# A change to a kernel

A Trainium2 kernel in Tile for eight cores. Each change is traced through the code before it is run; then its result is given, and at the end why.

## The inputs

From the reference program:

~~~python
kernel_name = 'mk_adaln_d1_jaxref_r4_500914'
~~~

The reference program's inputs, by name, type and shape, before any split over the cores:

~~~text
L0_attn_x: bfloat16 [4, 1024, 256]
L0_attn_norm_w: bfloat16 [256]
L0_attn_norm_b: bfloat16 [256]
L0_attn_in_proj_w: bfloat16 [256, 1024]
L0_attn_conv_w: bfloat16 [512, 4]
L0_attn_conv_b: bfloat16 [512]
L0_attn_x_proj_w: bfloat16 [512, 160]
L0_attn_dt_proj_w: bfloat16 [128, 512]
L0_attn_dt_proj_b: bfloat16 [512]
L0_attn_A_log: bfloat16 [512, 16]
L0_attn_D_param: bfloat16 [512]
L0_attn_out_proj_w: bfloat16 [512, 256]
L0_ffn_Wp1: bfloat16 [256, 128]
L0_ffn_bp1: bfloat16 [128]
L0_ffn_Wp2: bfloat16 [128, 8]
L0_ffn_bp2: bfloat16 [8]
L0_ffn_W1: bfloat16 [8, 256, 512]
L0_ffn_b1: bfloat16 [8, 512]
L0_ffn_W2: bfloat16 [8, 512, 256]
L0_ffn_b2: bfloat16 [8, 256]
L0_ffn_Wo: bfloat16 [256, 256]
L0_ffn_bo: bfloat16 [256]
L0_c: bfloat16 [4, 256]
L0_wmod: bfloat16 [256, 1536]
~~~

## The kernel

This version passes the check below. Parts that the changes do not touch are left out, as marked.

~~~python
import concourse.bass as bass
import concourse.tile as tile
from concourse import mybir
from concourse.libnrt import (
    PhysicalAddress,
    get_dma_mask_from_physical,
    logical_to_physical_core_id,
)
BF = mybir.dt.bfloat16
F32 = mybir.dt.float32
U32 = mybir.dt.uint32
ALU = mybir.AluOpType
AF = mybir.ActivationFunctionType
ET = mybir.EngineType
L = 1024
NS = 16
# ... lines 17 to 32 left out
def kernel(tc, ins, outs):
    nc = tc.nc
    out = outs[0]
    I = {k[3:]: v[tuple(slice(None) for _ in v.shape)] for k, v in ins.items()}
    pid = nc.partition_id()
    j = pid % 2
    from contextlib import ExitStack
    es = ExitStack()
    with es:
        cst = es.enter_context(tc.sbuf_pool(name="cst", bufs=1))
        dram = es.enter_context(
            tc.tile_pool(name="dram", bufs=1, space=bass.MemoryType.DRAM)
        )
        def T(shape, dt, name, pool=None):
            return (pool or cst).tile(shape, dt, name=name)
        yr = [T([128, 528], BF, "yr%d" % t) for t in range(2)]
        every = T([128, 7, 4, 256], BF, "every")
        xrv = [T([128, 512], BF, "xrv%d" % g) for g in range(2)]
        brv = [T([32, 512], BF, "brv%d" % g) for g in range(2)]
        xsn = [T([128, 512], BF, "xsn%d" % g) for g in range(2)]
        bsn = [T([32, 512], BF, "bsn%d" % g) for g in range(2)]
        cc = es.enter_context(
            tc.collective(
                replica_groups=[list(range(8))],
                shared_outs=[every[:], yr[0][:], yr[1][:]]
                + [a[:] for a in xrv]
                + [a[:] for a in brv],
                sems=8,
            )
        )
        sem_y = cc.sems[0:2]
        sem_x = cc.sems[2:4]
        sem_g = cc.sems[4:8]
        scp = es.enter_context(tc.sbuf_pool(name="scanc", bufs=1))
        sp = es.enter_context(tc.sbuf_pool(name="scan", bufs=3))
        head = tc.sbuf_pool(name="head", bufs=1)
        hp = head.__enter__()
        psw = es.enter_context(tc.psum_pool(name="psw", bufs=2))
        psh_cm = tc.psum_pool(name="psh", bufs=4)
        psh = psh_cm.__enter__()
        x_all = T([128, 8, 256], BF, "x_all")
        xsrc = I["attn_x"][0].rearrange("(t p) c -> p t c", p=128)
        cT = T([128, 2], BF, "cT", hp)
        nc.scalar.dma_start(out=cT[:], in_=I["c"][0].rearrange("(k p) -> p k", p=128))
        for a, b in ((0, 2), (2, 4), (4, 8)):
            nc.sync.dma_start(out=x_all[:, a:b, :], in_=xsrc[:, a:b, :])
# ... lines 79 to 90 stand in the diff
            .rearrange("o k -> (o k)")
            .unsqueeze(0)
            .to_broadcast([128, 1024]),
        )
        nc.sync.dma_start(out=wmod[:, :, 512:1536], in_=wmv[:, :, 512:1536])
        ident = T([128, 128], BF, "ident")
        nc.gpsimd.memset(ident[:], 1.0)
        nc.gpsimd.affine_select(
            out=ident[:],
            in_=ident[:],
            compare_op=ALU.is_equal,
            fill=0.0,
            base=0,
            pattern=[[-1, 128]],
            channel_multiplier=1,
        )
        mhalf = T([128, 8], F32, "mhalf")
        nc.gpsimd.memset(mhalf[:], -0.5)
        nw = T([128, 2], BF, "nw", hp)
        nb = T([128, 2], BF, "nb", hp)
        nc.gpsimd.dma_start(
            out=nw[:], in_=I["attn_norm_w"].rearrange("(k p) -> p k", p=128)
        )
        nc.gpsimd.dma_start(
            out=nb[:], in_=I["attn_norm_b"].rearrange("(k p) -> p k", p=128)
        )
        alog = T([128, 2, NS], BF, "alog", hp)
        nc.gpsimd.dma_start(
            out=alog[:], in_=I["attn_A_log"].rearrange("(k p) n -> p k n", p=128)
        )
        cb = T([128, 2], BF, "cb", hp)
        nc.gpsimd.dma_start(
            out=cb[:],
            in_=I["attn_conv_b"][bass.ds(j * 256, 256)].rearrange("(t p) -> p t", p=128),
        )
        xw = T([128, 2, 160], BF, "xw", hp)
        nc.sync.dma_start(
            out=xw[:],
            in_=I["attn_x_proj_w"][bass.ds(j * 256, 256), :].rearrange(
# ... lines 130 to 149 stand in the diff
                out=ow[:, 2 * h : 2 * h + 2, :],
                in_=owv[bass.ds(off, 256), :].rearrange("(t p) k -> p t k", p=128),
            )
        wp1 = T([128, 2, 128], BF, "wp1")
        nc.sync.dma_start(
            out=wp1[:], in_=I["ffn_Wp1"].rearrange("(k p) n -> p k n", p=128)
        )
        bp1 = T([128, 1], BF, "bp1")
        nc.sync.dma_start(out=bp1[:], in_=I["ffn_bp1"].rearrange("(p o) -> p o", o=1))
        wp2 = T([128, 8], BF, "wp2")
        nc.sync.dma_start(out=wp2[:], in_=I["ffn_Wp2"])
        bp2 = T([1, 8], BF, "bp2")
        nc.sync.dma_start(out=bp2[:], in_=I["ffn_bp2"].rearrange("(o e) -> o e", o=1))
        b1r = T([8, 512], BF, "b1r")
        nc.sync.dma_start(out=b1r[:], in_=I["ffn_b1"])
        b2r = T([8, 256], BF, "b2r")
        nc.sync.dma_start(out=b2r[:], in_=I["ffn_b2"])
        wo = T([128, 2, 256], BF, "wo")
        nc.sync.dma_start(
            out=wo[:], in_=I["ffn_Wo"].rearrange("(k p) n -> p k n", p=128)
        )
        bo = T([1, 256], BF, "bo")
        nc.sync.dma_start(out=bo[:], in_=I["ffn_bo"].rearrange("(o e) -> o e", o=1))
        one1 = T([1, 128], BF, "one1")
        nc.vector.memset(one1[:], 1.0)
        one1f = T([1, 1], F32, "one1f")
        nc.vector.memset(one1f[:], 1.0)
        epsc = T([128, 1], F32, "epsc")
        nc.vector.memset(epsc[:], 1e-5)
        onec = T([128, 1], F32, "onec")
# ... lines 180 to 248 stand in the diff
        nmr = T([128, 8], F32, "nmr", hp)
# ... lines 250 to 338 stand in the diff
        delta = T([128, 2, L], BF, "delta")
# ... lines 340 to 345 stand in the diff
            for k in range(2):
                pt = psw.tile([128, 512], BF, name="w")
                for t in range(4):
                    nc.tensor.transpose(
                        pt[:, 128 * t : 128 * t + 128],
# ... lines 351 to 391 stand in the diff
            for t in range(2):
# ... lines 393 to 405 stand in the diff
                for dst, src in ((xrv[g], xsn[g]), (brv[g], bsn[g])):
                    cc.remote_dma(
                        dst[:], src[:], remote_sem=sem_x[g], pid=pa.pnc,
                        routing_id=pa.rid, dma_engine_mask=mask,
                    )
                cc.wait_inc(
                    sem_x[g], 2 * bin(mask).count("1"), acquire=[xrv[g][:], brv[g][:]]
                )
# ... lines 414 to 421 stand in the diff
            for b in range(4):
                nc.tensor.transpose(
                    pbl[:, b, :],
# ... lines 425 to 440 stand in the diff
                du[:], delta[:, t, GS(g)], u[:, t, GS(g)], op=ALU.mult
            )
            pt = psw.tile([128, 512], BF, name="w")
            for b in range(4):
                nc.tensor.transpose(
                    pt[:, 128 * b : 128 * b + 128],
                    du[:, 128 * b : 128 * b + 128],
                    ident[:],
                )
# ... lines 450 to 456 stand in the diff
            nc.gpsimd.affine_select(
                out=diagB[:, n, 4 * g : 4 * g + 4, :],
                in_=Bl[:, 4 * g : 4 * g + 4, n : n + 1].to_broadcast([128, 4, 128]),
                compare_op=ALU.is_equal,
                fill=0.0,
                base=0,
                pattern=[[0, 4], [-1, 128]],
# ... lines 464 to 470 stand in the diff
        gb3 = T([128, 256], F32, "gb3")
        wog = T([128, 2, 256], BF, "wog")
        wp1f = T([128, 2, 128], F32, "wp1f")
        wp1a = T([128, 2, 128], F32, "wp1a")
        zeps = T([1, 2], F32, "zeps")
        nc.gpsimd.memset(zeps[:, 0:1], 0.0)
        nc.gpsimd.memset(zeps[:, 1:2], 1e-5)
        one1ff = T([1, 128], F32, "one1ff")
        nc.gpsimd.memset(one1ff[:], 1.0)
        wp2f = T([128, 8], F32, "wp2f")
        bp1f = T([128, 1], F32, "bp1f")
        bp2f = T([1, 8], F32, "bp2f")
# ... lines 483 to 501 stand in the diff
            nc.scalar.copy(out=bp1f[:], in_=bp1[:])
            nc.scalar.copy(out=bp2f[:], in_=bp2[:])
            for k in range(2):
                nc.scalar.activation(
                    wp1a[:, k, :], wp1[:, k, :], AF.Identity, scale=a2T[:, k : k + 1]
                )
            pcm = psw.tile([128, 128], F32, name="w")
            for k in range(2):
                nc.tensor.matmul(
                    pcm[:], onesm[:], wp1a[:, k, :], start=(k == 0), stop=(k == 1)
                )
            nc.vector.tensor_tensor(
                wp1a[:], wp1a[:], pcm[:].unsqueeze(1).to_broadcast([128, 2, 128]),
                op=ALU.subtract,
            )
            pb1 = psw.tile([128, 1], F32, name="w")
            for k in range(2):
                nc.tensor.matmul(
                    pb1[:], wp1f[:, k, :], sbT[:, k : k + 1], start=(k == 0), stop=(k == 1)
                )
            nc.vector.tensor_tensor(bp1f[:], bp1f[:], pb1[:], op=ALU.add)
        def pre3():
            nc.gpsimd.tensor_tensor(
                wog[:], wo[:], gb3[:].unsqueeze(1).to_broadcast([128, 2, 256]), op=ALU.mult
            )
            ptb = psw.tile([128, 6, 8], BF, name="w")
            for f in range(4):
                nc.tensor.transpose(
                    ptb[:, f, :], b1r[:, 128 * f : 128 * f + 128], ident[0:8, 0:8]
                )
            for f in range(2):
                nc.tensor.transpose(
                    ptb[:, 4 + f, :], b2r[:, 128 * f : 128 * f + 128], ident[0:8, 0:8]
                )
            nc.scalar.copy(out=b1T[:].rearrange("p e f -> p f e"), in_=ptb[:, 0:4, :])
            nc.scalar.copy(out=b2T[:].rearrange("p e f -> p f e"), in_=ptb[:, 4:6, :])
        def pre4():
            pbo = psw.tile([128, 256], F32, name="w")
            nc.tensor.matmul(pbo[:], one1[:], bo[:], start=True, stop=True)
            bob = T([128, 256], F32, "bob")
# ... lines 542 to 600 stand in the diff
        psy_cm = tc.psum_pool(name="psy", bufs=1, reuse_waits="tile")
        psy = psy_cm.__enter__()
        psb_cm = tc.psum_pool(name="psb", bufs=2, reuse_waits="tile")
        psb = psb_cm.__enter__()
        w1 = T([128, 8, 2, 512], BF, "w1", late)
        nc.sync.dma_start(
            out=w1[:], in_=I["ffn_W1"].rearrange("e (k p) f -> p e k f", p=128)
        )
        w2 = T([128, 8, 4, 256], BF, "w2", late)
        nc.sync.dma_start(
            out=w2[:], in_=I["ffn_W2"].rearrange("e (k p) f -> p e k f", p=128)
        )
        ygo = [T([128, 512], BF, "ygo%d" % t) for t in range(2)]
        ygs = [T([128, 528], BF, "ygs%d" % t) for t in range(2)]
        def lhs(dt, sl):
            return ygo[dt][:, sl] if dt < 2 else yr[dt - 2][:, sl]
        def lhs_last(dt):
            return (ygs[dt] if dt < 2 else yr[dt - 2])[:, 527:528]
        def po_acc(dt, first=False, last=False):
            for i in range(4):
                nc.tensor.matmul(
                    po[i // 2][:, i % 2, :],
                    lhs(dt, slice(128 * i, 128 * i + 128)),
                    owg[:, dt, :],
                    start=False,
                    stop=last and i % 2 == 1,
                )
        def po_init():
            for h in range(2):
                p = psw.tile([128, 2, 256], F32, name="w")
                po.append(p)
                for i in range(2):
                    nc.tensor.matmul(
                        p[:, i, :], ident[:], x_all[:, bass.ds(j * 4 + (2 * h + i), 1), :],
# ... lines 635 to 641 stand in the diff
                r = arm.logical % 8
                pa, mask = _peer(arm, r ^ 1)
                cc.remote_dma(
                    yr[t][:], ygs[t][:], remote_sem=sem_y[t], pid=pa.pnc,
                    routing_id=pa.rid, dma_engine_mask=mask,
                )
                cc.wait_inc(sem_y[t], bin(mask).count("1"), acquire=[yr[t][:]])
        ms_cm = tc.manual_schedule(
            engines={ET.Pool, ET.PE, ET.DVE, ET.Activation}
        )
        ms_cm.__enter__()
        LAG = 4
        DVE_N = (2, 6, 11, 25, 31)
        pys = [None, None]
        mms = {}
        def acc(s):
            t, n = divmod(s, NS)
            if n == 0:
                py = psy.tile([128, L], F32, name="py")
                pys[t] = py
                for g in range(2):
                    nc.tensor.matmul(
                        py[:, GS(g)], diagD[:, t, :], u[:, t, GS(g)], start=True, stop=False
                    )
            py = pys[t]
            for g in range(2):
                nc.tensor.matmul(
                    py[:, GS(g)], ident[:], mms[s][:, GS(g)],
                    start=False, stop=(n == NS - 1),
                )
        def gate(t):
            py = pys[t]
            nc.vector.tensor_tensor(
                ygs[t][:, 0:512],
                py[:, bass.ds(512 - j * 512, 512)],
                sres[:, t, bass.ds(512 - j * 512, 512)],
                op=ALU.mult,
            )
            nc.vector.tensor_tensor(
                ygs[t][:, 512:528], py[:, 1008:1024], sres[:, t, 1008:1024], op=ALU.mult
            )
            nc.vector.tensor_tensor(
                ygo[t][:],
                py[:, bass.ds(j * 512, 512)],
                sres[:, t, bass.ds(j * 512, 512)],
# ... lines 687 to 708 stand in the diff
                po_acc(0)
            if s == 21 + LAG:
                po_acc(2)
        for s in range(2 * NS):
            t, n = divmod(s, NS)
            dA = sp.tile([128, L], F32, name="dA")
            nc.scalar.activation(
                dA[:], delta[:, t, :], AF.Exp, scale=negA[:, t, n : n + 1]
            )
            last_dA = dA
            pbu = psb.tile([128, L], F32, name="pbu")
            for blk in range(8):
                nc.tensor.matmul(
                    pbu[:, 128 * blk : 128 * blk + 128],
                    duT[:, blk, 128 * t : 128 * t + 128],
                    diagB[:, n, blk, :],
                    start=True,
                    stop=True,
                )
            if s >= LAG:
                acc(s - LAG)
            hooks(s)
            hh = sp.tile([128, L], BF, name="hh", bufs=4)
            nc.vector.tensor_tensor_scan(
                out=hh[:],
                data0=dA[:],
                data1=pbu[:],
                initial=0.0,
                op0=ALU.mult,
                op1=ALU.add,
            )
            mm = sp.tile([128, L], BF, name="mm", bufs=5)
            mms[s] = mm
            eng = nc.vector if s in DVE_N else nc.gpsimd
            eng.tensor_tensor(mm[:], hh[:], crep[:, n, :], op=ALU.mult)
            if t == 0 and n + 3 < NS:
                diag(n + 3, 1)
            if s == 17 + LAG:
                exchange(0)
        for s in range(2 * NS - LAG, 2 * NS):
            acc(s)
        gate(1)
        exchange(1)
        ms_cm.__exit__(None, None, None)
        psb_cm.__exit__(None, None, None)
# ... lines 754 to 757 left out
        mt_cm = tc.manual_schedule(
            engines={ET.Pool, ET.PE, ET.DVE, ET.Activation}
        )
        mt_cm.__enter__()
        V = nc.vector
# ... lines 763 to 779 left out
        def warm2(n):
            w = ps2.tile([128, 512], F32, name="pF", bufs=3)
            for _ in range(n):
                nc.tensor.matmul(w[:], ident[:], u[:, 0, 0:512], start=True, stop=True)
# ... lines 784 to 786 left out
        for dt in (-2, -1, 0, 2, 1, 3):
            for k in range(2):
                ks = slice(128 * k, 128 * k + 128)
                if dt < 0:
                    l_ = x_all[:, 7, ks] if dt == -2 else gahl[:, ks]
                    r_ = ident[:, 127:128]
                else:
                    l_ = owg[:, dt, ks]
# ... lines 795 to 800 left out
        V.tensor_copy(out=xs_[:, :, 0], in_=plc[:])
        V.tensor_tensor(xs_[:, :, 1], xs_[:, :, 0], xs_[:, :, 0], op=ALU.mult)
# ... lines 803 to 812 left out
        def bn(i):
            V.bn_stats(out=st3[:, i, :], in_=po[i // 2][:, i % 2, :])
        def aggr(h):
            for i in (2 * h, 2 * h + 1):
                V.bn_aggr(out=mv3[:, i, :], in_=st3[:, i, :])
            hs = slice(2 * h, 2 * h + 2)
            V.tensor_scalar(rs3[:, hs], mv3[:, hs, 1], 1e-5, None, op0=ALU.add)
            nc.gpsimd.tensor_tensor(rs3[:, hs], rs3[:, hs], mhalf[:, hs], op=ALU.pow)
        def nmr3(h):
            hs = slice(2 * h, 2 * h + 2)
            V.scalar_tensor_tensor(
                nm3[:, hs], mv3[:, hs, 0], -1.0, rs3[:, hs], op0=ALU.mult, op1=ALU.mult
            )
        def nt_dve(i):
            V.tensor_scalar(
                nt[:, i, :], po[i // 2][:, i % 2, :], mv3[:, i, 0:1], rs3[:, i : i + 1],
                op0=ALU.subtract, op1=ALU.mult,
            )
        def nt_act(i):
            nc.scalar.activation(
                nt[:, i, :], po[i // 2][:, i % 2, :], AF.Identity,
                bias=nm3[:, i : i + 1], scale=rs3[:, i : i + 1],
            )
        def tr(h):
            p2 = ps2.tile([128, 2, 256], BF, name="pT", bufs=2)
            for i in range(2):
                for k in range(2):
                    nc.tensor.transpose(
                        p2[:, k, 128 * i : 128 * i + 128],
                        nt[:, 2 * h + i, 128 * k : 128 * k + 128],
                        ident[:],
                    )
            return p2
        def h2_evac(h, p2):
            tk = slice(256 * h, 256 * h + 256)
            V.tensor_scalar(
                h2T[:, 0, tk], p2[:, 0, :], a2T[:, 0:1], sbT[:, 0:1],
                op0=ALU.mult, op1=ALU.add,
            )
            nc.scalar.activation(
                h2T[:, 1, tk], p2[:, 1, :], AF.Identity, bias=sbT[:, 1:2], scale=a2T[:, 1:2]
            )
        def base_part(h):
            hs = slice(2 * h, 2 * h + 2)
            bv = base[:, hs, :]
            nc.gpsimd.tensor_tensor(
                bv, nt[:, hs, :], gba2[:].unsqueeze(1).to_broadcast([128, 2, 256]), op=ALU.mult
            )
            nc.gpsimd.tensor_tensor(
                bv, bv, bgs[:].unsqueeze(1).to_broadcast([128, 2, 256]), op=ALU.add
            )
        def base_add(h):
            bv = base[:, 2 * h : 2 * h + 2, :]
            V.tensor_tensor(bv, bv, po[h][:], op=ALU.add)
        bn(0)
        bn(1)
        V.tensor_copy(out=ms[:], in_=rt[:, 0:2])
        V.scalar_tensor_tensor(
            vr[:], ms[:, 0:1], ms[:, 0:1], ms[:, 1:2], op0=ALU.mult, op1=ALU.subtract
        )
        V.tensor_scalar(vr[:], vr[:], -1.0, 1e-5, op0=ALU.mult, op1=ALU.max)
        nc.gpsimd.tensor_tensor(vr[:], vr[:], mhalf[:, 0:1], op=ALU.pow)
# ... lines 875 to 879 left out
        nc.scalar.activation(gr[:], rt[:, 2:3], AF.Gelu, bias=bp1f[:], scale=vr[:])
# ... lines 881 to 886 left out
        V.tensor_copy(out=lg[:], in_=rt[0:1, 8:16])
        V.max(out=mx[:], in_=lg[:])
        V.max_index(out=ix[:], in_max=mx[:], in_values=lg[:])
# ... lines 890 to 901 left out
        def w1_part(h, f):
            tk = slice(256 * h, 256 * h + 256)
            pf = ps2.tile([128, 256], F32, name="pF", bufs=3)
            for k in range(2):
                nc.tensor.matmul(
                    pf[:],
                    w1[:, bass.ds(e_pe, 1), k, 128 * f : 128 * f + 128],
# ... lines 909 to 912 left out
            nc.scalar.activation(
                aT[:, f, tk], pf[:], AF.Gelu, bias=b1T[:, bass.ds(e_act, 1), f]
            )
        def w2_part(h):
            tk = slice(256 * h, 256 * h + 256)
            pq = ps2.tile([128, 2, 256], F32, name="pT", bufs=2)
            for f in range(4):
                for q in range(2):
                    nc.tensor.matmul(
                        pq[:, q, :],
                        w2[:, bass.ds(e_pe, 1), f, 128 * q : 128 * q + 128],
# ... lines 924 to 927 left out
            nc.scalar.activation(
                rT[:, 0, tk], pq[:, 0, :], AF.Identity, bias=b2T[:, bass.ds(e_act, 1), 0]
            )
            V.tensor_scalar(
                rT[:, 1, tk], pq[:, 1, :], b2T[:, bass.ds(e_dve, 1), 1], None, op0=ALU.add
            )
        ov = out.rearrange("b (s i p) c -> p (b s) i c", s=2, p=128)
        def gather(i):
            for arm in tc.SwitchCoreId([ET.Pool, ET.SP]):
# ... lines 937 to 956 left out
        def fin_part(h):
            for i in (2 * h, 2 * h + 1):
# ... lines 959 to 967 left out
                V.tensor_tensor(fin[i][:], pfin[:], base[:, i, :], op=ALU.add)
# ... lines 969 to 984 left out
~~~

## The check

Each version is built for the chip and then run in the instruction-level simulator with its race detector on. The run must end, and the outputs must be finite and agree with the reference within bounds. A version can fail by a data race, a semaphore race, a deadlock, NaN or inf, wrong values, a read of memory that it has not written, or a refusal by the build. The simulator fills memory that was never written with NaN and refuses most reads of bytes that still belong to an earlier tile. Tile gives a tile its slot at its first write; tiles of one tag take their slots in the order in which the code first writes them, while other ready work may be reordered; a deadlock over slots is found when the kernel is built.

## Change 1, to the kernel above

~~~diff
--- before.py
+++ after.py
@@ -79,12 +79,13 @@
         wmod = T([128, 2, 1536], BF, "wmod", hp)
         wmv = I["wmod"].rearrange("(k p) n -> p k n", p=128)
         nc.scalar.dma_start(out=wmod[:, :, 0:512], in_=wmv[:, :, 0:512])
-        in_w = T([128, 2, 512], BF, "in_w", hp)
+        in_w = T([128, 2, 256], BF, "in_w", hp)
+        in_wr = T([128, 2, 256], BF, "in_wr")
         iw = I["attn_in_proj_w"].rearrange("(k p) n -> p k n", p=128)
         cwr = T([128, 1024], BF, "cwr", hp)
         cwv = I["attn_conv_w"]
         HO = ((0, j * 256), (1, 256 - j * 256))
-        nc.sync.dma_start(out=in_w[:, :, 0:256], in_=iw[:, :, bass.ds(j * 256, 256)])
+        nc.sync.dma_start(out=in_w[:], in_=iw[:, :, bass.ds(j * 256, 256)])
         nc.sync.dma_start(
             out=cwr[:],
             in_=cwv[bass.ds(j * 256, 256), :]
@@ -130,20 +131,20 @@
                 "(t p) k -> p t k", p=128
             ),
         )
-        dtw = T([128, 256], BF, "dtw", hp)
+        dtw = T([128, 256], BF, "dtw")
         nc.sync.dma_start(out=dtw[:], in_=I["attn_dt_proj_w"])
         dtb = T([128, 2], BF, "dtb", hp)
         nc.sync.dma_start(
             out=dtb[:], in_=I["attn_dt_proj_b"].rearrange("(k p) -> p k", p=128)
         )
         nc.sync.dma_start(
-            out=in_w[:, :, 256:512], in_=iw[:, :, bass.ds(j * 256 + 512, 256)]
+            out=in_wr[:], in_=iw[:, :, bass.ds(j * 256 + 512, 256)]
         )
         dpar = T([128, 2], BF, "dpar", hp)
         nc.sync.dma_start(
             out=dpar[:], in_=I["attn_D_param"].rearrange("(k p) -> p k", p=128)
         )
-        ow = T([128, 4, 256], BF, "ow")
+        ow = T([128, 4, 256], BF, "ow", hp)
         owv = I["attn_out_proj_w"]
         for h, off in HO:
             nc.sync.dma_start(
@@ -180,69 +181,20 @@
         nc.vector.memset(onec[:], 1.0)
         onesm = T([128, 128], F32, "onesm")
         nc.gpsimd.memset(onesm[:], 1.0 / 256.0)
-        hnT = T([128, 2, 4 + L], BF, "hnT", hp)
+        hnT = T([128, 2, 4 + L], BF, "hnT")
         nc.vector.memset(hnT[:, :, 0:4], 0.0)
         csr = T([128, 2, 128], BF, "csr", hp)
-        with tc.manual_schedule(engines={ET.Activation}):
-            nc.scalar.activation(
-                csr[:], cT[:].unsqueeze(2).to_broadcast([128, 2, 128]), AF.Silu
-            )
-            nc.scalar.preload_act_table_set("natural_log_exp_and_others")
         a1 = T([128, 256], BF, "a1", hp)
         sa = T([128, 256], BF, "sa", hp)
-        def mod_mm(q):
-            pm = psw.tile([128, 512], F32, name="w")
-            for k in range(2):
-                nc.tensor.matmul(
-                    pm[:],
-                    csr[:, k, :],
-                    wmod[:, k, 512 * q : 512 * q + 512],
-                    start=(k == 0),
-                    stop=(k == 1),
-                )
-            return pm
-        pm = mod_mm(0)
-        def warmup(n):
-            warm = psh.tile([128, 512], F32, name="px")
-            for _ in range(n):
-                nc.tensor.matmul(
-                    warm[:], csr[:, 0, :], wmod[:, 0, 0:512], start=True, stop=True
-                )
-        warmup(6)
-        nc.vector.tensor_copy(out=sa[:], in_=pm[:, 0:256])
-        nc.vector.tensor_scalar(a1[:], pm[:, 256:512], 1.0, None, op0=ALU.add)
-        negA = T([128, 2, NS], F32, "negA")
-        nc.scalar.activation(negA[:], alog[:], AF.Exp)
-        nc.vector.tensor_scalar(negA[:], negA[:], -1.0, None, op0=ALU.mult)
-        ga = T([128, 256], F32, "ga")
-        gb = T([128, 256], F32, "gb")
+        ga = T([128, 256], F32, "ga", hp)
+        gb = T([128, 256], F32, "gb", hp)
         a2r = T([128, 256], F32, "a2r", hp)
         sbr = T([128, 256], F32, "sbr", hp)
         gtmp = T([128, 256], F32, "gtmp", hp)
         graw = T([128, 2, 256], F32, "graw", hp)
-        pm = mod_mm(1)
-        nc.scalar.copy(out=graw[:, 0, :], in_=pm[:, 0:256])
-        nc.scalar.copy(out=sbr[:], in_=pm[:, 256:512])
-        pm = mod_mm(2)
-        nc.scalar.activation(a2r[:], pm[:, 0:256], AF.Identity, bias=onec[:])
-        nc.scalar.copy(out=graw[:, 1, :], in_=pm[:, 256:512])
-        pcol = psw.tile([128, 2, 2], F32, name="w")
-        for q, base_c in ((0, 768), (1, 1024)):
-            for kc in range(2):
-                for k in range(2):
-                    c0 = base_c + 128 * kc
-                    nc.tensor.matmul(
-                        pcol[:, q, kc : kc + 1],
-                        wmod[:, k, c0 : c0 + 128],
-                        csr[:, k, 0:1],
-                        start=(k == 0),
-                        stop=(k == 1),
-                    )
         sbT = T([128, 2], F32, "sbT")
         a2T = T([128, 2], F32, "a2T")
-        nc.vector.tensor_copy(out=sbT[:], in_=pcol[:, 0, :])
-        nc.vector.tensor_scalar(a2T[:], pcol[:, 1, :], 1.0, None, op0=ALU.add)
-        warmup(14)
+        negA = T([128, 2, NS], F32, "negA")
         st = T([128, 8, 6], F32, "st", hp)
         mv = T([128, 8, 2], F32, "mv", hp)
         rs = T([128, 8], F32, "rs", hp)
@@ -250,89 +202,17 @@
         st2 = T([128, 8, 6], F32, "st2", hp)
         mv2 = T([128, 8, 2], F32, "mv2", hp)
         rs2 = T([128, 8], F32, "rs2", hp)
-        h_all = T([128, 8, 256], BF, "h_all")
+        nmr2 = T([128, 8], F32, "nmr2", hp)
+        h_all = T([128, 8, 256], BF, "h_all", hp)
         hn = T([128, 8, 256], BF, "hn", hp)
-        def ln_stats(src, st, mv, rs, ts):
-            a, b = ts[0], ts[-1] + 1
-            for t in ts:
-                nc.vector.bn_stats(out=st[:, t, :], in_=src(t))
-            for t in ts:
-                nc.vector.bn_aggr(out=mv[:, t, :], in_=st[:, t, :])
-            nc.vector.tensor_scalar(rs[:, a:b], mv[:, a:b, 1], 1e-5, None, op0=ALU.add)
-            nc.gpsimd.tensor_tensor(rs[:, a:b], rs[:, a:b], mhalf[:, a:b], op=ALU.pow)
-        def ln_stats_act(src, st, mv, rs, ts):
-            a, b = ts[0], ts[-1] + 1
-            for t in ts:
-                nc.vector.bn_stats(out=st[:, t, :], in_=src(t))
-            for t in ts:
-                nc.vector.bn_aggr(out=mv[:, t, :], in_=st[:, t, :])
-            nc.scalar.activation(rs[:, a:b], mv[:, a:b, 1], AF.Ln, bias=epsc[:])
-            nc.scalar.activation(rs[:, a:b], rs[:, a:b], AF.Exp, scale=-0.5)
-        G = [list(range(0, 4)), list(range(4, 8))]
-        def ts_dve(dst, src, mv, rs, t):
-            nc.vector.tensor_scalar(
-                dst[:, t, :],
-                src[:, t, :],
-                mv[:, t, 0:1],
-                rs[:, t : t + 1],
-                op0=ALU.subtract,
-                op1=ALU.mult,
-            )
-        def modul(g):
-            hv = h_all[:, 4 * g : 4 * g + 4, :]
-            nc.vector.tensor_tensor(
-                hv, hv, a1[:].unsqueeze(1).to_broadcast([128, 4, 256]), op=ALU.mult
-            )
-            nc.vector.tensor_tensor(
-                hv, hv, sa[:].unsqueeze(1).to_broadcast([128, 4, 256]), op=ALU.add
-            )
-        ln_stats_act(lambda t: x_all[:, t, :], st, mv, rs, G[0])
-        for t in G[0]:
-            ts_dve(h_all, x_all, mv, rs, t)
-        modul(0)
-        ln_stats_act(lambda t: h_all[:, t, :], st2, mv2, rs2, G[0])
-        for t in G[0]:
-            ts_dve(hn, h_all, mv2, rs2, t)
-        ln_stats_act(lambda t: x_all[:, t, :], st, mv, rs, G[1])
-        nc.vector.scalar_tensor_tensor(
-            nmr[:, 4:8], mv[:, 4:8, 0], -1.0, rs[:, 4:8], op0=ALU.mult, op1=ALU.mult
-        )
-        for t in G[1]:
-            nc.scalar.activation(
-                h_all[:, t, :],
-                x_all[:, t, :],
-                AF.Identity,
-                bias=nmr[:, t : t + 1],
-                scale=rs[:, t : t + 1],
-            )
-        modul(1)
-        ln_stats_act(lambda t: h_all[:, t, :], st2, mv2, rs2, G[1])
-        for t in G[1]:
-            ts_dve(hn, h_all, mv2, rs2, t)
         Wf = T([128, 4, 2, 256], BF, "Wf", hp)
-        for t in range(2):
-            osl = slice(128 * t, 128 * t + 128)
-            cwt = cwr[:, 512 * t : 512 * t + 512].rearrange("p (o k) -> p k o", k=4)
-            for k in range(2):
-                nc.gpsimd.tensor_tensor(
-                    Wf[:, :, k, osl],
-                    in_w[:, k, osl].unsqueeze(1).to_broadcast([128, 4, 128]),
-                    cwt,
-                    op=ALU.mult,
-                )
         nwf = T([128, 2], F32, "nwf", hp)
         nbf = T([128, 2], F32, "nbf", hp)
         cbf = T([128, 2], F32, "cbf", hp)
-        dtbf = T([128, 2], F32, "dtbf", hp)
+        dtbf = T([128, 2], F32, "dtbf")
         dparf = T([128, 2], F32, "dparf", hp)
-        nc.vector.tensor_copy(out=nwf[:], in_=nw[:])
-        nc.vector.tensor_copy(out=nbf[:], in_=nb[:])
-        nc.vector.tensor_copy(out=cbf[:], in_=cb[:])
-        nc.vector.tensor_copy(out=dtbf[:], in_=dtb[:])
-        nc.vector.tensor_copy(out=dparf[:], in_=dpar[:])
         u = T([128, 2, L], BF, "u")
         sres = T([128, 2, L], BF, "sres")
-        drT = T([128, L], BF, "drT", hp)
         BCT = T([32, L], BF, "BCT", hp)
         Bl = T([128, 8, NS], BF, "Bl")
         cdram = dram.tile([16, L], BF, name="cdram")
@@ -340,6 +220,70 @@
         duT = T([128, 8, 256], BF, "duT")
         crep = T([128, NS, L], BF, "crep", scp)
         diagB = T([128, NS, 8, 128], BF, "diagB", scp)
+        diagD = T([128, 2, 128], BF, "diagD")
+        V = nc.vector
+        def mod_mm(q):
+            pm = psw.tile([128, 512], F32, name="w")
+            for k in range(2):
+                nc.tensor.matmul(
+                    pm[:],
+                    csr[:, k, :],
+                    wmod[:, k, 512 * q : 512 * q + 512],
+                    start=(k == 0),
+                    stop=(k == 1),
+                )
+            return pm
+        def warmup(n):
+            warm = psh.tile([128, 512], F32, name="px")
+            for _ in range(n):
+                nc.tensor.matmul(
+                    warm[:], csr[:, 0, :], wmod[:, 0, 0:512], start=True, stop=True
+                )
+        def bn_head(src, st, t):
+            V.bn_stats(out=st[:, t, :], in_=src[:, t, :])
+        def ag_head(st, mv, ts):
+            for t in ts:
+                V.bn_aggr(out=mv[:, t, :], in_=st[:, t, :])
+        def rstd_head(mv, rs, g):
+            gs = slice(4 * g, 4 * g + 4)
+            nc.scalar.activation(rs[:, gs], mv[:, gs, 1], AF.Ln, bias=epsc[:])
+            nc.scalar.activation(rs[:, gs], rs[:, gs], AF.Exp, scale=-0.5)
+        def nmr_head(mv, rs, nm, g):
+            gs = slice(4 * g, 4 * g + 4)
+            V.scalar_tensor_tensor(
+                nm[:, gs], mv[:, gs, 0], -1.0, rs[:, gs], op0=ALU.mult, op1=ALU.mult
+            )
+        def ts_on(eng, dst, src, mv, rs, t):
+            eng.tensor_scalar(
+                dst[:, t, :],
+                src[:, t, :],
+                mv[:, t, 0:1],
+                rs[:, t : t + 1],
+                op0=ALU.subtract,
+                op1=ALU.mult,
+            )
+        def ts_act(dst, src, nm, rs, t):
+            nc.scalar.activation(
+                dst[:, t, :], src[:, t, :], AF.Identity,
+                bias=nm[:, t : t + 1], scale=rs[:, t : t + 1],
+            )
+        def modul(g):
+            hv = h_all[:, 4 * g : 4 * g + 4, :]
+            V.tensor_tensor(
+                hv, hv, a1[:].unsqueeze(1).to_broadcast([128, 4, 256]), op=ALU.mult
+            )
+            V.tensor_tensor(
+                hv, hv, sa[:].unsqueeze(1).to_broadcast([128, 4, 256]), op=ALU.add
+            )
+        def conv_fold(t, k):
+            osl = slice(128 * t, 128 * t + 128)
+            cwt = cwr[:, 512 * t : 512 * t + 512].rearrange("p (o k) -> p k o", k=4)
+            nc.gpsimd.tensor_tensor(
+                Wf[:, :, k, osl],
+                in_w[:, k, osl].unsqueeze(1).to_broadcast([128, 4, 128]),
+                cwt,
+                op=ALU.mult,
+            )
         def GS(g):
             return slice(512 * g, 512 * g + 512)
         def transposes(g):
@@ -351,41 +295,40 @@
                         hn[:, 4 * g + t, 128 * k : 128 * k + 128],
                         ident[:],
                     )
-                nc.scalar.activation(
-                    hnT[:, k, 4 + 512 * g : 4 + 512 * g + 512],
-                    pt[:],
-                    AF.Identity,
-                    bias=nbf[:, k : k + 1],
-                    scale=nwf[:, k : k + 1],
-                )
+                o = hnT[:, k, 4 + 512 * g : 4 + 512 * g + 512]
+                if k == 0:
+                    nc.scalar.activation(
+                        o, pt[:], AF.Identity, bias=nbf[:, k : k + 1], scale=nwf[:, k : k + 1]
+                    )
+                else:
+                    V.tensor_scalar(
+                        o, pt[:], nwf[:, k : k + 1], nbf[:, k : k + 1],
+                        op0=ALU.mult, op1=ALU.add,
+                    )
         def in_proj(g, t):
-            if True:
-                px = psh.tile([128, 512], F32, name="px")
-                for k in range(2):
-                    for tap in range(4):
-                        o = 1 + tap + 512 * g
-                        nc.tensor.matmul(
-                            px[:],
-                            Wf[:, tap, k, 128 * t : 128 * t + 128],
-                            hnT[:, k, o : o + 512],
-                            start=(k == 0 and tap == 0),
-                            stop=(k == 1 and tap == 3),
-                        )
-                nc.scalar.activation(
-                    u[:, t, GS(g)], px[:], AF.Silu, bias=cbf[:, t : t + 1]
-                )
-        def res_proj(g):
-            for t in range(2):
-                px = psh.tile([128, 512], F32, name="px")
-                for k in range(2):
+            px = psh.tile([128, 512], F32, name="px")
+            for k in range(2):
+                for tap in range(4):
+                    o = 1 + tap + 512 * g
                     nc.tensor.matmul(
                         px[:],
-                        in_w[:, k, 256 + 128 * t : 384 + 128 * t],
-                        hnT[:, k, 4 + 512 * g : 516 + 512 * g],
-                        start=(k == 0),
-                        stop=(k == 1),
-                    )
-                nc.scalar.activation(sres[:, t, GS(g)], px[:], AF.Silu)
+                        Wf[:, tap, k, 128 * t : 128 * t + 128],
+                        hnT[:, k, o : o + 512],
+                        start=(k == 0 and tap == 0),
+                        stop=(k == 1 and tap == 3),
+                    )
+            nc.scalar.activation(u[:, t, GS(g)], px[:], AF.Silu, bias=cbf[:, t : t + 1])
+        def res_proj(g, t):
+            px = psw.tile([128, 512], F32, name="w")
+            for k in range(2):
+                nc.tensor.matmul(
+                    px[:],
+                    in_wr[:, k, 128 * t : 128 * t + 128],
+                    hnT[:, k, 4 + 512 * g : 516 + 512 * g],
+                    start=(k == 0),
+                    stop=(k == 1),
+                )
+            nc.scalar.activation(sres[:, t, GS(g)], px[:], AF.Silu)
         pdc = {}
         def x_proj(g):
             pd = psh.tile([128, 512], F32, name="pd", bufs=1)
@@ -393,13 +336,13 @@
                 nc.tensor.matmul(
                     pd[:], xw[:, t, 0:128], u[:, t, GS(g)], start=(t == 0), stop=(t == 1)
                 )
-            nc.vector.tensor_copy(out=xsn[g][:], in_=pd[:])
+            V.tensor_copy(out=xsn[g][:], in_=pd[:])
             pc = psh.tile([32, 512], F32, name="pc", bufs=1)
             for t in range(2):
                 nc.tensor.matmul(
                     pc[:], xw[:, t, 128:160], u[:, t, GS(g)], start=(t == 0), stop=(t == 1)
                 )
-            nc.vector.tensor_copy(out=bsn[g][:], in_=pc[:])
+            nc.scalar.copy(out=bsn[g][:], in_=pc[:])
             for arm in tc.SwitchCoreId([ET.Pool]):
                 r = arm.logical % 8
                 pa, mask = _peer(arm, r ^ 1)
@@ -414,8 +357,8 @@
             pdc[g] = (pd, pc)
         def x_sum(g):
             pd, pc = pdc[g]
-            nc.vector.tensor_tensor(drT[:, GS(g)], pd[:], xrv[g][:], op=ALU.add)
-            nc.vector.tensor_tensor(BCT[:, GS(g)], pc[:], brv[g][:], op=ALU.add)
+            V.tensor_tensor(xrv[g][:], pd[:], xrv[g][:], op=ALU.add)
+            V.tensor_tensor(BCT[:, GS(g)], pc[:], brv[g][:], op=ALU.add)
             nc.sync.dma_start(out=cdram[:, GS(g)], in_=BCT[16:32, GS(g)])
         def b_part(g):
             pbl = psw.tile([128, 4, 32], BF, name="w")
@@ -425,16 +368,15 @@
                     BCT[:, 512 * g + 128 * b : 512 * g + 128 * b + 128],
                     ident[0:32, 0:32],
                 )
-            nc.vector.tensor_copy(out=Bl[:, 4 * g : 4 * g + 4, :], in_=pbl[:, :, 0:16])
-        def dt_part(g):
-            for t in range(2):
-                pz = psh.tile([128, 512], F32, name="px")
-                nc.tensor.matmul(
-                    pz[:], dtw[:, 128 * t : 128 * t + 128], drT[:, GS(g)], start=True, stop=True
-                )
-                nc.scalar.activation(
-                    delta[:, t, GS(g)], pz[:], AF.Softplus, bias=dtbf[:, t : t + 1]
-                )
+            V.tensor_copy(out=Bl[:, 4 * g : 4 * g + 4, :], in_=pbl[:, :, 0:16])
+        def dt_part(t, g, pool, name):
+            pz = pool.tile([128, 512], F32, name=name)
+            nc.tensor.matmul(
+                pz[:], dtw[:, 128 * t : 128 * t + 128], xrv[g][:], start=True, stop=True
+            )
+            nc.scalar.activation(
+                delta[:, t, GS(g)], pz[:], AF.Softplus, bias=dtbf[:, t : t + 1]
+            )
         def du_part(t, g, eng):
             du = sp.tile([128, 512], BF, name="mm", bufs=5)
             eng.tensor_tensor(
@@ -450,7 +392,7 @@
             o = duT[:, 4 * g : 4 * g + 4, 128 * t : 128 * t + 128]
             i_ = pt[:].rearrange("p (b d) -> p b d", b=4)
             if t == 0:
-                nc.vector.tensor_copy(out=o, in_=i_)
+                V.tensor_copy(out=o, in_=i_)
             else:
                 nc.scalar.copy(out=o, in_=i_)
         def diag(n, g):
@@ -464,7 +406,7 @@
                 channel_multiplier=1,
             )
         owg = T([128, 4, 256], BF, "owg")
-        gahs = []
+        gah = T([128, 4, 256], BF, "gah")
         gahl = T([128, 256], BF, "gahl")
         gba2 = T([128, 256], F32, "gba2")
         bgs = T([128, 256], F32, "bgs")
@@ -483,19 +425,6 @@
         b1T = T([128, 8, 4], F32, "b1T")
         b2T = T([128, 8, 2], F32, "b2T")
         po = []
-        def pre0():
-            gah = T([128, 4, 256], BF, "gah")
-            gahs.append(gah)
-            nc.gpsimd.tensor_tensor(
-                gah[:],
-                h_all[:, bass.ds(j * 4, 4), :],
-                ga[:].unsqueeze(1).to_broadcast([128, 4, 256]),
-                op=ALU.mult,
-            )
-        def pre1():
-            nc.gpsimd.tensor_tensor(
-                owg[:], ow[:], ga[:].unsqueeze(1).to_broadcast([128, 4, 256]), op=ALU.mult
-            )
         def pre2():
             nc.scalar.copy(out=wp1f[:], in_=wp1[:])
             nc.scalar.copy(out=wp2f[:], in_=wp2[:])
@@ -542,59 +471,129 @@
             nc.scalar.copy(out=bob[:], in_=pbo[:])
             nc.gpsimd.tensor_tensor(bob[:], bob[:], gb3[:], op=ALU.mult)
             nc.gpsimd.tensor_tensor(bgs[:], bgs[:], bob[:], op=ALU.add)
-        for q, dst in ((0, ga), (1, gb)):
+        def gate_vec(q, dst):
             g_ = graw[:, q, :]
-            nc.vector.tensor_scalar(gtmp[:], g_, 0.0, 2.0, op0=ALU.is_ge, op1=ALU.mult)
-            nc.vector.scalar_tensor_tensor(
-                dst[:], g_, -1.0, g_, op0=ALU.mult, op1=ALU.max
-            )
-            nc.vector.tensor_scalar(dst[:], dst[:], 0.25, None, op0=ALU.max)
-            nc.vector.scalar_tensor_tensor(
+            V.tensor_scalar(gtmp[:], g_, 0.0, 2.0, op0=ALU.is_ge, op1=ALU.mult)
+            V.scalar_tensor_tensor(dst[:], g_, -1.0, g_, op0=ALU.mult, op1=ALU.max)
+            V.tensor_scalar(dst[:], dst[:], 0.25, None, op0=ALU.max)
+            V.scalar_tensor_tensor(
                 dst[:], gtmp[:], -1.0, dst[:], op0=ALU.add, op1=ALU.mult
             )
-        nc.gpsimd.tensor_tensor(gba2[:], gb[:], a2r[:], op=ALU.mult)
-        nc.gpsimd.tensor_tensor(bgs[:], gb[:], sbr[:], op=ALU.mult)
-        nc.gpsimd.tensor_tensor(gahl[:], h_all[:, 7, :], ga[:], op=ALU.mult)
-        ms_cm = tc.manual_schedule(engines={ET.Activation, ET.Pool})
+        ms_cm = tc.manual_schedule(
+            engines={ET.Pool, ET.PE, ET.DVE, ET.Activation}
+        )
         ms_cm.__enter__()
+        nc.scalar.activation(
+            csr[:], cT[:].unsqueeze(2).to_broadcast([128, 2, 128]), AF.Silu
+        )
+        nc.scalar.preload_act_table_set("natural_log_exp_and_others")
+        pm = mod_mm(0)
+        warmup(5)
+        for t in range(4):
+            bn_head(x_all, st, t)
+        ag_head(st, mv, range(4))
+        rstd_head(mv, rs, 0)
+        V.tensor_copy(out=sa[:], in_=pm[:, 0:256])
+        V.tensor_scalar(a1[:], pm[:, 256:512], 1.0, None, op0=ALU.add)
+        for t in range(4):
+            ts_on(V, h_all, x_all, mv, rs, t)
+        modul(0)
+        for t in range(4):
+            bn_head(h_all, st2, t)
+        ag_head(st2, mv2, range(4))
+        nc.scalar.activation(negA[:], alog[:], AF.Exp)
+        for k in range(2):
+            conv_fold(0, k)
+        for k in range(2):
+            conv_fold(1, k)
+        pm = mod_mm(1)
+        nc.scalar.copy(out=graw[:, 0, :], in_=pm[:, 0:256])
+        nc.scalar.copy(out=sbr[:], in_=pm[:, 256:512])
+        pm = mod_mm(2)
+        nc.scalar.activation(a2r[:], pm[:, 0:256], AF.Identity, bias=onec[:])
+        nc.scalar.copy(out=graw[:, 1, :], in_=pm[:, 256:512])
+        rstd_head(mv2, rs2, 0)
+        pcol = psw.tile([128, 2, 2], F32, name="w")
+        for q, base_c in ((0, 768), (1, 1024)):
+            for kc in range(2):
+                for k in range(2):
+                    c0 = base_c + 128 * kc
+                    nc.tensor.matmul(
+                        pcol[:, q, kc : kc + 1],
+                        wmod[:, k, c0 : c0 + 128],
+                        csr[:, k, 0:1],
+                        start=(k == 0),
+                        stop=(k == 1),
+                    )
+        warmup(12)
+        for t in range(4, 8):
+            bn_head(x_all, st, t)
+        ag_head(st, mv, range(4, 8))
+        rstd_head(mv, rs, 1)
+        V.tensor_copy(out=nwf[:], in_=nw[:])
+        V.tensor_copy(out=nbf[:], in_=nb[:])
+        for t in range(4):
+            ts_on(V, hn, h_all, mv2, rs2, t)
+        nmr_head(mv, rs, nmr, 1)
+        for t in (4, 5):
+            ts_act(h_all, x_all, nmr, rs, t)
+        ts_on(nc.gpsimd, h_all, x_all, mv, rs, 7)
+        ts_on(V, h_all, x_all, mv, rs, 6)
         transposes(0)
-        warmup(3)
+        modul(1)
+        for t in range(4, 8):
+            bn_head(h_all, st2, t)
+        ag_head(st2, mv2, range(4, 8))
+        rstd_head(mv2, rs2, 1)
+        V.tensor_copy(out=cbf[:], in_=cb[:])
+        V.tensor_copy(out=dtbf[:], in_=dtb[:])
+        V.tensor_copy(out=dparf[:], in_=dpar[:])
+        nmr_head(mv2, rs2, nmr2, 1)
+        ts_act(hn, h_all, nmr2, rs2, 6)
+        ts_on(nc.gpsimd, hn, h_all, mv2, rs2, 7)
+        for t in (4, 5):
+            ts_on(V, hn, h_all, mv2, rs2, t)
         in_proj(0, 0)
+        in_proj(0, 1)
+        V.tensor_copy(out=sbT[:], in_=pcol[:, 0, :])
+        V.tensor_scalar(a2T[:], pcol[:, 1, :], 1.0, None, op0=ALU.add)
         transposes(1)
-        in_proj(0, 1)
         x_proj(0)
-        res_proj(0)
         in_proj(1, 0)
         in_proj(1, 1)
+        gate_vec(0, ga)
         x_sum(0)
         b_part(0)
-        for n in range(8):
+        for n in range(10):
             diag(n, 0)
         x_proj(1)
-        res_proj(1)
-        dt_part(0)
-        du_part(0, 0, nc.vector)
-        for n in range(8, 12):
-            diag(n, 0)
+        gab = ga[:].unsqueeze(1).to_broadcast([128, 4, 256])
+        V.tensor_tensor(owg[:], ow[:], gab, op=ALU.mult)
+        dt_part(0, 0, psh, "px")
+        du_part(0, 0, V)
         x_sum(1)
-        dt_part(1)
+        dt_part(0, 1, psh, "px")
         b_part(1)
         for n in range(NS):
             nc.sync.dma_start(
                 out=crep[:, n, :], in_=cdram[n : n + 1, :].to_broadcast([128, L])
             )
-        du_part(0, 1, nc.vector)
+        for t in range(2):
+            V.tensor_scalar(
+                diagD[:, t, :], ident[:], dparf[:, t : t + 1], None, op0=ALU.mult
+            )
+        du_part(0, 1, V)
         for n in range(3):
             diag(n, 1)
-        for n in range(12, NS):
+        for n in range(10, NS):
             diag(n, 0)
+        V.tensor_tensor(gah[:], h_all[:, bass.ds(j * 4, 4), :], gab, op=ALU.mult)
+        V.tensor_tensor(gahl[:], h_all[:, 7, :], ga[:], op=ALU.mult)
+        gate_vec(1, gb)
+        V.tensor_scalar(gb3[:], gb[:], 0.3, None, op0=ALU.mult)
+        V.tensor_tensor(gba2[:], gb[:], a2r[:], op=ALU.mult)
+        V.tensor_tensor(bgs[:], gb[:], sbr[:], op=ALU.mult)
         ms_cm.__exit__(None, None, None)
-        nc.vector.tensor_scalar(gb3[:], gb[:], 0.3, None, op0=ALU.mult)
-        diagD = T([128, 2, 128], BF, "diagD")
-        for t in range(2):
-            nc.vector.tensor_scalar(
-                diagD[:, t, :], ident[:], dparf[:, t : t + 1], None, op0=ALU.mult
-            )
         psh_cm.__exit__(None, None, None)
         head.__exit__(None, None, None)
         late = es.enter_context(tc.sbuf_pool(name="late", bufs=1, reuse_waits="tile"))
@@ -635,7 +634,7 @@
                         start=(i == 0), stop=False
                     )
                     nc.tensor.matmul(
-                        p[:, i, :], ident[:], gahs[0][:, 2 * h + i, :], start=False, stop=False
+                        p[:, i, :], ident[:], gah[:, 2 * h + i, :], start=False, stop=False
                     )
         def exchange(t):
             for arm in tc.SwitchCoreId([ET.Pool]):
@@ -687,22 +686,26 @@
                 op=ALU.mult,
             )
         def hooks(s):
+            if s == 2:
+                for g in range(2):
+                    dt_part(1, g, psw, "w")
             if s == 5:
                 du_part(1, 0, nc.vector)
             if s == 6:
                 du_part(1, 1, nc.vector)
             if s == 8:
+                res_proj(0, 0)
+                res_proj(0, 1)
+                res_proj(1, 0)
+                res_proj(1, 1)
+            if s == 10:
                 pre2()
-            if s == 9:
+            if s == 11:
                 pre3()
-            if s == 10:
+            if s == 12:
                 pre4()
-            if s == 17:
-                pre0()
             if s == 15 + LAG:
                 gate(0)
-            if s == 16 + LAG:
-                pre1()
             if s == 19 + LAG:
                 po_init()
             if s == 20 + LAG:
~~~

### Trace

1. Diff by hunk.
   - Weights: `in_w` halves to [128,2,256] in head and `in_wr` is new in cst. `dtw`, `hnT` and `dtbf` move to cst; `ow`, `ga`, `gb` and `h_all` move to head.
   - The old head block (Silu, `mod_mm`, `negA`, layer norms, conv fold, casts) is removed as straight-line code; functions are defined instead.
   - `nmr2` is new and `drT` goes. `diagD` is declared earlier.
   - `transposes` evacuates on ACT and DVE; `res_proj(g, t)` uses psw tag "w"; `bsn` is copied on ACT.
   - `x_sum` writes into `xrv[g]`, and `dt_part(t, g, pool, name)` reads it.
   - `gah` is a plain tile; `pre0` and `pre1` go; `gate_vec` is new.
   - A manual schedule over Pool, PE, DVE and ACT now holds the whole head.
   - `hooks` gains s == 2 (`dt_part(1, g)`) and s == 8 (`res_proj`); `pre2`, `pre3`, `pre4` move to s = 10, 11, 12.

2. Space. Per partition, cst gains `in_wr` 1024, `dtw` 512, `hnT` 2·1028·2 = 4112 and `dtbf` 8. It loses `ow` 2048, `ga` and `gb` 2048 and `h_all` 4096, a net −2536. Head gains `ow` 2048, `ga`/`gb` 2048, `h_all` 4096 and `nmr2` 32. It loses 1024 of `in_w`, 512, 4112, 2048 of `drT` and 8, a net +520. The sum shrinks. In PSUM, psw 2 + px 4 + pd 1 + pc 1 = 8 banks; later psw 2 + psy 2 + psb 4 = 8. Space closes.

3. Do moved tiles outlive head? After `head.__exit__`, `dt_part(1, g, psw, "w")` reads `dtw`, `xrv` and `dtbf`, while `res_proj` reads `in_wr` and `hnT`. All are cst. `owg`, `gah`, `gahl`, `gba2` and `bgs` are made inside head and live in cst. The head-resident `ga`, `gb`, `ow` and `h_all` have their last printed readers before the exit. Some tail lines are left out and are not judged.

4. Tag "w", two slots, PE in program order. Is there a cycle around `pcol`? The first writes run pm0, pm1, pm2, pcol, then two `pt` of `transposes(0)`. `pcol` is read only by `V.tensor_copy(out=sbT[:], in_=pcol[:, 0, :])` and the `a2T` line, which stand after `in_proj(0, 1)`. On DVE they follow the k = 1 evacuation of `transposes(0)`. So `pcol` holds one slot across both `pt`. pt(k=0) takes the slot of pm2, whose readers are the ACT copies to `a2r` and `graw`. pt(k=1) takes whichever slot is free. That is pt(k=0)'s, once the ACT activation has read it; ACT reaches it without needing pt(k=1). If slots were bound strictly in rotation, pt(k=1) would need `pcol`'s and a cycle would exist. Slots come from a pool of free ones, so one slot keeps circulating and this stays a small risk of a deadlock.

5. Other order cycles. `x_proj(1)` needs the single pd and pc slots, freed by `x_sum(0)`, which precedes it on DVE. `x_sum(0)` needs the Pool wait on `sem_x[0]`. That wait stands before the first `diag(n, 0)`, and Pool's earlier `ts_on` for tile 7 of `hn` needs DVE work that stands earlier too. At s = 8, four `res_proj` tiles pass through two slots, each freed by an ACT Silu queued behind `dA` 8. `dA` 8 needs scan 5, already issued. No cycle appears.

6. In-place `xrv`. `V.tensor_tensor(xrv[g][:], pd[:], xrv[g][:], op=ALU.add)` takes one PSUM input and one SBUF input at equal addresses, one element for one element. The peer writes `xrv[g]` once, and `cc.wait_inc(... acquire=[xrv[g][:], brv[g][:]])` stands before the sum. The send reads `xsn`, not `xrv`. The Trainium skill says only the full count of a DMA semaphore shows that data landed, and the wait asks for both masks' full count. No race is seen.

7. Head numerics, first group. `st` and `mv` for t = 0..3 come from `bn_head(x_all, ...)`, then `rstd_head` (Ln, then Exp at −0.5), `ts_on`, `modul(0)`, the second statistics, and `hn`. For the second group tiles 4 and 5 go to ACT with `nmr`, 6 to DVE and 7 to Pool; `modul(1)` covers 4..7. In `hn`, 6 is ACT, 7 Pool, 4 and 5 DVE. Every tile is covered. The Pool operands are all in SBUF.

8. Each removed line against its successor. `ga`, `gb`, `sa`, `a1`, `a2r`, `sbr`, `sbT`, `a2T`, the three vector casts, `dtbf`, `dparf`, `gb3` and `diagD` all reappear. For `negA` the removed block held two lines: `nc.scalar.activation(negA[:], alog[:], AF.Exp)` and `nc.vector.tensor_scalar(negA[:], negA[:], -1.0, None, op0=ALU.mult)`. The new schedule has the first only. Is the sign restored elsewhere? No added line writes `negA` again, and no added line alters `alog`. The reader is unchanged: `dA[:], delta[:, t, :], AF.Exp, scale=negA[:, t, n : n + 1]`.

9. Consequence. `negA` = exp(A_log) > 0, and `delta` is a Softplus output, hence positive. So `dA` = exp(delta·A) > 1 everywhere, where it should be below 1. The scan forms h = dA·h + pbu over 1024 columns with `op0=ALU.mult, op1=ALU.add`. The product of the factors is exp(A·Σdelta). With delta near 0.7 and A near 1 the exponent is about 700, while fp32 overflows near 88. Even delta near 0.01 with A near 16 gives about 160. So `hh` reaches inf within a row at s = 0 or soon after. `mm` = `hh`·`crep` is inf, and the identity matmul in `acc` multiplies inf by the zeros of `ident` and spreads NaN across partitions. The input magnitudes are not printed, so finite but wrong values remain a small alternative.

10. Remaining places. `gab` reads `ga` after `gate_vec(0, ga)`; `gahl` reads `h_all` tile 7 after `modul(1)`. `sres` is written at s = 8, before `gate(0)` at s = 19. `delta[:, 1]` is written at s = 2, before `du_part(1, 0)` at s = 5 and `dA` at s = 16. `owg` precedes `po_acc`. All are ordered.

11. Weighing. The lost negation holds on every schedule and should turn the scan to inf and NaN. The `pcol` slot is a cycle only under strict rotation, which would be met at the build but is unlikely. Wrong finite values would need unusually small delta and A. The forecast is inf or NaN on the way.

Verdict before the run: it produces NaN or inf (chance of passing: 3 in 100).

### Result

The version produced NaN or inf.

~~~text
concourse.bass_interp.WorkerFailure: Worker process crashed during simulation: 7 (exit code 1), 8 (exit code 1)
Worker 7 raised bass_rust.NonfiniteError: dt.bfloat16@delta_235_set:[[2048, 128], [1, 1024]]_acted has 1 nonfinite elements, 0.000762939453125%
(The other workers' errors are in this exception's `raised`, and on stderr.)
~~~

## Trying a fix

Steps 8 and 9 found the lost sign of `negA`. The message names the bf16 `delta` of the `dA` activation: one nonfinite element in 128·1024, or 0.000762939453125%. With `_acted` likely marking the `AF.Exp` result, `dA` overflows before the scan does.

~~~diff
--- before.py
+++ after.py
@@ -503,4 +503,5 @@
         ag_head(st2, mv2, range(4))
         nc.scalar.activation(negA[:], alog[:], AF.Exp)
+        V.tensor_scalar(negA[:], negA[:], -1.0, None, op0=ALU.mult)
         for k in range(2):
             conv_fold(0, k)
~~~

With the sign back, every factor `dA` is exp of a negative product and lies below 1, so neither the activation nor the scan can grow without bound. The added DVE line waits only for the ACT line before it, which needs `alog` and earlier ACT work, so it closes no cycle. It takes no new tile. The build already accepted the slots around `pcol`. A race or a wrong value that the early stop hid remains the main risk. Chance of passing: 88 in 100.

The patched version passed the check.

The run confirms that the lost sign was the only fault the check meets; the patched version was not run on a chip. The patch cures it and keeps the whole change. DVE now waits, in its fixed order, for the ACT `AF.Exp` on `negA` at that line. Any later DVE place before the scan loop would do as well, for example beside the cast to `dparf`.

## Why change 1 failed

The deciding rule is from the Trainium skill's page on ScalarE: an ACTIVATE computes func(scale * in + bias), so the sign of `scale=negA[:, t, n : n + 1]` decides whether Exp shrinks or grows with `delta`. Before the change, the in-place DVE multiplication by -1.0 kept that product from being positive.

On a chip the same arithmetic gives a growing recurrence and wrong results, so this harms a run there too (not run).

The trace in hindsight. Step 8 decided it: of the two lines on `negA`, "The new schedule has the first only". Step 9 names a later place than the message does: "`hh` reaches inf within a row at s = 0 or soon after". The trip s is not printed, and the values of delta and A in that step were guesses.

Step 5 is false in "`x_sum(0)` needs the Pool wait on `sem_x[0]`": by default `cc.wait_inc` executes nothing and holds no engine; the read of `xrv` waits. Step 4's doubt over `pcol` is settled, since the failing version was built and ran, and the patched version, which keeps that order, passed.

To carry over. When straight-line setup is rewritten as functions plus a new schedule, match every removed write of each buffer with an added one, in particular the second, in-place write that only flips a sign.
